# A change to a kernel

A Trainium2 kernel in raw Bass. Each change is traced through the code before it is run; then its result is given, and at the end why.

## The inputs

From the reference program:

~~~python
kernel_name = 'mk_gnn_resnorm_d4_gnn_r32_1d32cd'
~~~

The reference program's inputs, by name, type and shape:

~~~text
x: float32 [3125, 128]
src: int32 [50000]
dst: int32 [50000]
edge_attr_64: float32 [50000, 64]
edge_type_32: int32 [50000]
edge_type_8: int32 [50000]
edge_weight: float32 [50000]
node_type_16: int32 [3125]
L0_gnn_lin_neigh_w: float32 [3, 128, 128]
L0_gnn_lin_root_w: float32 [3, 128, 128]
L0_gnn_lin_root_b: float32 [3, 128]
L0_gnn_ln_w: float32 [3, 128]
L0_gnn_ln_b: float32 [3, 128]
L1_gnn_We1: float32 [64, 128]
L1_gnn_be1: float32 [128]
L1_gnn_We2: float32 [128, 128]
L1_gnn_be2: float32 [128]
L1_gnn_Wt: float32 [1, 128]
L1_gnn_bt: float32 [128]
L1_gnn_Wn1: float32 [256, 128]
L1_gnn_bn1: float32 [128]
L1_gnn_Wn2: float32 [128, 128]
L1_gnn_bn2: float32 [128]
L2_gnn_W1: float32 [8, 128, 128]
L2_gnn_Wl1: float32 [128, 128]
L2_gnn_b1: float32 [128]
L2_gnn_W2: float32 [8, 128, 128]
L2_gnn_Wl2: float32 [128, 128]
L2_gnn_b2: float32 [128]
L3_gnn_Wk: float32 [2, 16, 128, 128]
L3_gnn_Wq: float32 [2, 16, 128, 128]
L3_gnn_Wv: float32 [2, 16, 128, 128]
L3_gnn_Wa: float32 [2, 16, 128, 128]
L3_gnn_Watt: float32 [2, 8, 32, 16, 16]
L3_gnn_Wmsg: float32 [2, 8, 32, 16, 16]
L3_gnn_pri: float32 [2, 8, 32]
L3_gnn_skip: float32 [2, 16]
L3_gnn_ln_g: float32 [2, 128]
L3_gnn_ln_b: float32 [2, 128]
L3_gnn_ff_w: float32 [128, 128]
L3_gnn_ff_b: float32 [128]
~~~

## The kernel

This version passes the check below. Parts that the changes do not touch are left out, as marked.

~~~python
from contextlib import ExitStack
import itertools
import concourse.bass as bass
from concourse import mybir
ALU = mybir.AluOpType
ACT = mybir.ActivationFunctionType
AX = mybir.AxisListType
F32 = mybir.dt.float32
I32 = mybir.dt.int32
ds = bass.ds
P = 128
N = 3125
E = 50000
H = 128
NB = -(-N // P)
NP = NB * P
LAST = N - (NB - 1) * P
LAST_ROWS = 64
TABLE_NODES = (NB - 1) * P + LAST_ROWS
BANKS = -(-NB // 4)
U = 16
HALF = U // 2
QUADS = U // 4
TILES = 4 * -(-E // (4 * P))
STEPS = -(-(-(-E // P) + NB - 1) // U) * U
TRIPS = STEPS // U
ALL_QUADS = STEPS // 4
SHARE_TILES = 2 * 2 * ALL_QUADS
EDGE_TILES = -(-E // P)
TILE_QUADS = -(-EDGE_TILES // 4)
# ... lines 31 to 56 left out
        self.sem, self.base = sem, 0
    def at(self, count):
        return count + self.base
# ... lines 60 to 73 left out
def build(nc, A, out):
    ctx = ExitStack()
    with ctx:
        def sb(name, shape, dt=F32):
            return ctx.enter_context(nc.sbuf_tensor(name, shape, dt))
        def signal(name):
            return Signal(ctx.enter_context(nc.semaphore(name)))
        def dram(name, shape, dt=F32):
            return nc.dram_tensor(name, shape, dt, kind="Internal").ap()
        table = dram("table", [NP, H])
        table8 = dram("table8", [NP * R8, H])
        table32 = dram("table32", [TABLE_NODES * T32, 2 * H])
# ... lines 86 to 109 left out
        idx_s = sb("idx_s", [P, STEPS], I32)
        rsum = sb("rsum", [P, NB])
        deg = sb("deg", [P, NB])
        Xn = sb("Xn", [P, NB, H])
        Lx = sb("Lx", [P, NB, H])
        work = sb("work", [P, 3 * NP])
        XT, HF = work[:, 0:NP], work[:, 2 * NP:3 * NP]
        Hn = work[:, NP:2 * NP].rearrange("p (b f) -> p b f", f=H)
        deep = work[:, NP:NP + 4 * DEEP * P].rearrange("p (u e) -> p u e", e=P)
        link = sb("link", [P, GSTEPS * P + 1])
        grown = sb("grown", [1, 4, P])
        pos_i = sb("pos_i", [P, NB], I32)
        tile_type = sb("tile_type", [P, SORT_TILES], I32)
        onehot = sb("onehot", [P, U, P])
        red = sb("red", [P, 4, NB])
        wts = sb("wts", [P, 6, H])
        vecs = sb("vecs", [P, 16])
        bc = sb("bc", [P, 2, H])
        brow = sb("brow", [1, H])
        arena = sb("arena", [P, 23936])
        ring = arena[:, 23936 - RING * 2 * H:23936]
        arena_at = nc.sbuf_base - 4 * 23936
        ring_at = arena_at + 4 * (23936 - RING * 2 * H)
        ps = ctx.enter_context(nc.psum_tensor("ps", [P, 8, 512], F32))
        acc, misc = ps[:, 0:7, :], ps[:, 7, :]
        accf = acc.rearrange("p a b -> p (a b)")
        acc_nodes = accf[:, 0:NP].rearrange("p (b f) -> p b f", f=H)
        iota_ps, spare = misc[:, 0:P], accf[:, NP:NP + NB]
        quad_sums = misc[0:ALL_QUADS, :]
        loaded = signal("loaded")
        stored = signal("stored")
        consts = signal("consts")
        vdone = signal("vdone")
        pdone = signal("pdone")
        idx_ready = signal("idx_ready")
        placed = signal("placed")
        weights_in = signal("weights_in")
# ... lines 147 to 152 stand in the diff
        quad_done = signal("quad_done")
        turned = signal("turned")
        evac = signal("evac")
        made = signal("made")
        copied = signal("copied")
        mixed = signal("mixed")
        centred = signal("centred")
        squared = signal("squared")
        varied = signal("varied")
        rooted = signal("rooted")
        scaled = signal("scaled")
        node_in = [signal(f"node_in{b}") for b in range(NB)]
        group_in = [signal(f"group_in{g}") for g in range(SORT_TILES // 4)]
        group_out = [signal(f"group_out{r}") for r in range(6)]
        rows_ready = signal("rows_ready")
        ring_in = [signal(f"ring_in{u}") for u in range(HALF)]
        ring_out = [signal(f"ring_out{u}") for u in range(U)]
        edge_out = [signal(f"edge_out{u}") for u in range(2)]
        row_in = [signal(f"row_in{r}") for r in range(QUADS)]
        cols_turned = signal("cols_turned")
        cols_copied = signal("cols_copied")
        cols_stored = signal("cols_stored")
        summed = signal("summed")
        totals_out = signal("totals_out")
        members_made = signal("members_made")
        produced = signal("produced")
        weighed = signal("weighed")
        paired = signal("paired")
        row_below, row_split = arena[0:CROWS, 0:NB], arena[0:CROWS, 32:32 + NB]
        rows_before = arena[:, 64:64 + NB]
        count_c, thr_c, base_c, dd_c = (arena[0:NB, 100 + r:101 + r] for r in range(4))
        split_below = arena[0:NB, 128:128 + CCOLS]
        count_d, base_d, dd_d = (arena[0:NB, 544 + 32 * r:544 + 32 * r + NB] for r in range(3))
        dd_w = arena[0:NB, 640:640 + P]
        reached = arena[0:NB, 1024:1024 + STEPS]
        split_rows, blk_ps, delta_ps = acc[0:NB, 5, 0:CCOLS], acc[:, 6, 0:STEPS], acc[:, 5, 0:STEPS]
        dst_i = Hn[0:CROWS, 0:4, :].rearrange("p a b -> p (a b)").bitcast(I32)[:, 0:CCOLS]
# ... lines 190 to 229 left out
        with nc.Block() as block:
# ... lines 231 to 290 left out
            def _(dve):
# ... lines 292 to 346 left out
                ch(dve.tensor_scalar(slot_f, tile_f, float(EDGE_TILES - 1), None, ALU.min))
                ch(dve.tensor_scalar(turn_f, slot_f, float(RING), None, ALU.is_ge))
                for r in range(2, -(-EDGE_TILES // RING)):
# ... lines 350 to 363 left out
                    cols = STEPS if f in (1, 4) else TILES
                    ch(dve.tensor_copy(dests[f][:, 0:cols], acc[:, f, 0:cols]))
                ch(dve.tensor_scalar(dv_s[:, :], dl_s[:, :], 1.0, None, ALU.add))
                ch(dve.tensor_tensor(dl_s[:, :], dl_s[:, :], blk128, ALU.subtract))
                ch(dve.scalar_tensor_tensor(valid, dl_s[:, :], 0.0, valid, ALU.is_ge, ALU.mult))
                ch(dve.scalar_tensor_tensor(valid, dl_s[:, :], float(P), valid, ALU.is_lt, ALU.mult))
                ch(dve.tensor_tensor(dv_s[:, :], dv_s[:, :], valid, ALU.mult))
                ch(dve.scalar_tensor_tensor(dl_s[:, :], dl_s[:, :], 1.0, valid, ALU.add, ALU.mult))
                ch(dve.tensor_scalar(dl_s[:, :], dl_s[:, :], 1.0, None, ALU.subtract))
                ch(dve.tensor_copy(idx_s[:, 0:TILES], src_s[:, 0:TILES]))
                ch.close()
        loaded.base, stored.base, consts.base, made.base, turned.base, mixed.base, copied.base = 16, 64, 10, 5, 9, 1, 1
        def onehots(dve, weight, after=None, iota=None, home=onehot):
            depth = home.shape[1] // 4
            if iota is None:
                iota = iota_row[:, :]
            else:
                ch = Chain(dve, vdone)
                ch(dve.tensor_copy(iota, iota_row[:, :]))
                ch.close()
            def body(i, first):
                for q in range(QUADS):
                    n = i * QUADS + q
                    j = i * U + 4 * q
                    at = 4 * (n % depth)
                    if n >= depth:
                        dve.wait_ge(quad_done.sem, quad_done.at(n - depth + 1))
                    if weight is None:
                        is_dst = dve.tensor_tensor(home[:, at:at + 4, :], iota.unsqueeze(1).to_broadcast([P, 4, P]),
                                                   dl_s[:, ds(j, 4)].unsqueeze(2).to_broadcast([P, 4, P]), ALU.is_equal)
                    else:
                        for c in range(4):
                            is_dst = dve.tensor_scalar(home[:, at + c, :], iota, dl_s[:, ds(j + c, 1)], weight[:, ds(j + c, 1)],
                                                       ALU.is_equal, ALU.mult)
                    is_dst.then_inc(onehot_ready.sem, 1)
                    if after is not None:
                        after(i, q, first)
            trips(dve, body)
# ... lines 402 to 408 stand in the diff
            for t in range(EDGE_TILES):
# ... lines 410 to 421 stand in the diff
            regs, places = addresses(pe, blk_i[0:1, j:j + n], PSUM_AT, 0, (NB - 1) * P)
            return regs, [v // 4 for v in places]
        def step_slots(eng, j, n=U, behind=(0,)):
            regs, places = addresses(eng, slot_i[0:1, j:j + n], arena_at, 23936 - RING * 2 * H, 23936 - 2 * H)
            columns = [[(v + 4 * b) // 4 for v in places] for b in behind]
            return (regs, *columns)
        def step_need(eng, n):
            return eng.value_load(need_i[0:1, ds(n, 1)], min_val=1, max_val=TILE_QUADS)
        totals_sb = XT[0:ALL_QUADS, 1024:1536]
        by_quad = XT[0:ALL_QUADS, 0:STEPS].rearrange("p (c n) -> p c n", c=4)
        quad_block = XT[0:ALL_QUADS, 512:516]
        def quad_total(pe, n):
            mm = pe.matmul(quad_sums, picks[:, ALL_QUADS - n:2 * ALL_QUADS - n], deep[:, 4 * (n % DEEP):4 * (n % DEEP) + 4, :].rearrange("p c e -> p (c e)"),
                           start=(n == 0), stop=(n == ALL_QUADS - 1), skip_group_check=True)
            if n == ALL_QUADS - 1:
                mm.then_inc(summed.sem, 1)
        def take_totals(act):
            act.wait_ge(summed.sem, summed.at(1))
            act.activation(totals_sb, quad_sums, ACT.Copy).then_inc(totals_out.sem, 1)
        def add_totals(pe):
            pe.wait_ge(totals_out.sem, totals_out.at(1))
            for c in range(4):
                pe.matmul(spare, totals_sb[:, c * P:(c + 1) * P], members[0:ALL_QUADS, c, :], start=(c == 0), stop=(c == 3), skip_group_check=True)
        def quad_members(dve):
            ch = Chain(dve, vdone)
            ch(dve.tensor_tensor(by_quad, blk_i[0:ALL_QUADS, 0:STEPS].rearrange("p (n c) -> p c n", c=4),
                                 ident[0:ALL_QUADS, 0:ALL_QUADS].unsqueeze(1).to_broadcast([ALL_QUADS, 4, ALL_QUADS]), ALU.mult))
            ch(dve.tensor_reduce(quad_block, by_quad, AX.X, ALU.add))
            ch(dve.tensor_scalar(quad_block, quad_block, -float(PSUM_AT), 1.0 / (4 * P), ALU.add, ALU.mult))
            ch(dve.tensor_tensor(members[0:ALL_QUADS, :, :], iota_row[0:ALL_QUADS, 0:NB].unsqueeze(1).to_broadcast([ALL_QUADS, 4, NB]),
                                 quad_block.unsqueeze(2).to_broadcast([ALL_QUADS, 4, NB]), ALU.is_equal))
            dve.sem_inc(members_made.sem, 1)
            ch.close()
        def totals_over():
            summed.base += 1
            totals_out.base += 1
        def release_steps(dve, n):
            need = step_need(dve, n)
            dve.wait_ge(onehot_ready.sem, onehot_ready.at(n + 1))
            dve.wait_ge(arrived.sem, need + arrived.base)
            dve.sem_inc(step_ready.sem, 1)
        def quad_pass_over():
            onehot_ready.base += ALL_QUADS
            quad_done.base += ALL_QUADS
        def gather_pass_over():
# ... lines 467 to 473 stand in the diff
                if row is None:
                    pe.matmul(accf[:, a:b], ident[:, :], zeros[:, 0:b - a], start=True, stop=False, skip_group_check=True)
                else:
                    pe.matmul(accf[:, a:b].rearrange("p (b f) -> p b f", f=H), ones[0:1, :],
                              row.unsqueeze(1).to_broadcast([1, len(blocks), H]), start=True, stop=False, skip_group_check=True)
        def turn_nodes(pe, source, need):
            for k in range(BANKS):
                need(k)
                for b in span(k)[2]:
                    mm = pe.transpose(accf[:, b * P:(b + 1) * P],
                                      source[:, b, :] if len(source.shape) == 3 else source[:, b * P:(b + 1) * P], ident[:, :])
                mm.then_inc(turned.sem, 1)
        def normalise(ch, dve, src, dst):
            mean, var = red[:, 0, :], red[:, 1, :]
            def over(v):
                return v.unsqueeze(2).to_broadcast([P, NB, H])
            ch(dve.tensor_reduce(mean, src, AX.X, ALU.add))
            ch(dve.tensor_scalar(mean, mean, 1.0 / H, None, ALU.mult))
            dve.tensor_tensor(dst, src, over(mean), ALU.subtract).then_inc(centred.sem, 1)
            dve.wait_ge(squared.sem, squared.at(1))
            ch(dve.tensor_reduce(var, arena[:, 0:NP].rearrange("p (b f) -> p b f", f=H), AX.X, ALU.add))
            dve.tensor_scalar(var, var, 1.0 / H, EPS, ALU.mult, ALU.add).then_inc(varied.sem, 1)
            dve.wait_ge(rooted.sem, rooted.at(1))
            ch(dve.reciprocal(var, var))
            return dve.tensor_tensor(dst, dst, over(var), ALU.mult)
        def normalise_act(act, dst):
            act.wait_ge(centred.sem, centred.at(1))
            act.activation(arena[:, 0:NP], dst.rearrange("p b f -> p (b f)"), ACT.Square).then_inc(squared.sem, 1)
            act.wait_ge(varied.sem, varied.at(1))
            act.activation(red[:, 1, :], red[:, 1, :], ACT.Sqrt).then_inc(rooted.sem, 1)
        def normalised():
            for s in (centred, squared, varied, rooted):
                s.base += 1
        def residual_norm_phase(prepare=None):
            with nc.Block() as block:
                @block.scalar
                def _(act):
# ... lines 511 to 522 left out
        def table_phase(src, scale=1.0, bias=0.0, loads=(), w=None, row=None, index=None):
            with nc.Block() as block:
                @block.sync
                def _(sp):
                    load_phase_part(sp, loads)
                    if w is not None:
                        sp.wait_ge(copied.sem, copied.at(BANKS))
                        sp.dma_start(table.rearrange("(b p) f -> p b f", p=P),
# ... lines 531 to 542 left out
                                          row.unsqueeze(1).to_broadcast([1, len(blocks), H]), start=True, stop=False, skip_group_check=True)
                            for b in blocks:
                                mm = pe.matmul(accf[:, b * P:(b + 1) * P], XT[:, b * P:(b + 1) * P], w,
                                               start=(row is None), stop=True, skip_group_check=True)
                            mm.then_inc(made.sem, 1)
                @block.scalar
                def _(act):
                    act.wait_ge(loaded.sem, loaded.at(16 * len(loads)))
                    for k in range(BANKS):
                        a, b, _ = span(k)
                        act.wait_ge(turned.sem, turned.at(k + 1))
                        act.activation(XT[:, a:b], accf[:, a:b], ACT.Identity, scale=scale, bias=bias).then_inc(evac.sem, 1)
                @block.vector
                def _(dve):
                    ch = Chain(dve, vdone)
                    if index is not None:
                        ch(dve.scalar_tensor_tensor(w1_f, src_s[:, 0:TILES], float(index[1]), index[0][:, 0:TILES], ALU.mult, ALU.add))
                        ch(dve.tensor_copy(idx_s[:, 0:TILES], w1_f))
                    if w is not None:
                        for k in range(BANKS):
                            a, b, _ = span(k)
                            dve.wait_ge(made.sem, made.at(k + 1))
                            dve.tensor_copy(HF[:, a:b], accf[:, a:b]).then_inc(copied.sem, 1)
                    ch.close()
            loaded.base += 16 * len(loads)
            turned.base += BANKS
            evac.base += BANKS
            if w is not None:
                made.base += BANKS
                copied.base += BANKS
                stored.base += 16
        w1_f = arena[:, 7000:7000 + TILES]
        def aggregate_phase(tab, weight, root=None, row=None, sums=None, edges=None, ahead=None):
            with nc.Block() as block:
                @block.gpsimd
                def _(pool):
                    if ahead:
# ... lines 580 to 586 stand in the diff
                        ahead.vector(dve)
                    def then(i, q, first):
                        release_steps(dve, i * QUADS + q)
                        if edges:
                            edges.join(i, q, first)
                    onehots(dve, weight, then, iota=None if edges or sums else iota_ps, home=deep)
                    if sums:
                        quad_members(dve)
                    if edges:
                        edges.join_last(dve)
                @block.tensor
                def _(pe):
                    if ahead:
                        ahead.tensor(pe)
                    fill_rows(pe, row)
                    def root_product(b):
                        pe.matmul(accf[:, b * P:(b + 1) * P], XT[:, b * P:(b + 1) * P], root, start=False, stop=False, skip_group_check=True)
                    if edges:
                        pe.wait_ge(loaded.sem, loaded.at(16 * edges.LOADS))
                    def fetch(n):
                        if n >= ALL_QUADS:
                            return None
                        return step_blocks(pe, 4 * n, 8), step_slots(pe, 4 * n, 8)
                    held = [None]
                    def body(i, first):
                        if edges is None:
                            block_regs, blocks = step_blocks(pe, i * U)
                            slot_regs, slots = step_slots(pe, i * U)
                        elif first:
                            held[0] = fetch(0)
                        for u in range(U):
                            if u % 4 == 0:
                                if edges:
                                    edges.hidden(pe, i, u // 4, first)
                                if edges and u % 8 == 0:
                                    (block_regs, blocks), (slot_regs, slots) = held[0]
                                if sums:
# ... lines 624 to 626 left out
                            if u % 4 == 2 and edges:
                                if u % 8 == 2:
                                    held[0] = fetch(i * QUADS + u // 4 + 2)
                                edges.output(pe, i, u // 4, first)
                            o = deep[:, (i * U + u) % (4 * DEEP), :]
                            b, slot = (blocks[u % 8], slots[u % 8]) if edges else (blocks[u], slots[u])
# ... lines 633 to 638 left out
                            if edges and u % 8 == 7:
                                release(pe, block_regs + slot_regs)
                        if edges is None:
                            release(pe, block_regs + slot_regs)
                    trips(pe, body)
                    if edges:
                        edges.products_last(pe)
# ... lines 646 to 656 left out
                if edges:
                    @block.sync
                    def _(sp):
                        edges.transfers(sp)
                    @block.scalar
                    def _(act):
                        edges.activations(act)
# ... lines 664 to 669 left out
            if edges:
                edges.over()
# ... lines 672 to 846 left out
        def sp_table(sp):
            whole = table.rearrange("(b p) f -> p b f", p=P)
# ... lines 849 to 863 left out
        def act_squares(act, k, src, done, home=None):
            act.wait_ge(centred.sem, centred.at(done))
# ... lines 866 to 961 left out
                            for b in span(k)[2]:
                                inst = dve.scalar_tensor_tensor(Xn[:, b, :], Hn[:, b, :], red[:, 1, b:b + 1], Lx[:, b, :], ALU.mult, ALU.add)
                            ch(inst)
                            dve_mean(ch, dve, k, Xn, red)
                        dve_deviation(ch, dve, 2 * BANKS, 2)
                    for k in range(BANKS):
                        dve_scale(dve, k, src)
                        if last and k > 1:
                            dve_add_row(dve, k - 2, HF, lin_b[:, 0, :], k - 1, copied)
                    if last:
                        for k in range(BANKS - 2, BANKS):
                            dve_add_row(dve, k, HF, lin_b[:, 0, :], k + 1, copied)
                    else:
                        for k in range(BANKS):
                            dve_add_row(dve, k, root_v, lin_b[:, l + 1, :], BANKS + k + 1, None)
                    ch.close()
            loaded.base += 16 * len(loads)
            mixed.base += BANKS
            evac.base += BANKS
            scaled.base += BANKS
            for s in (centred, squared):
                s.base += BANKS * (2 if last else 1)
            for s in (varied, rooted):
                s.base += 2 if last else 1
            table_made(not last)
        first_level_phase()
        for l in range(L0):
            aggregate_phase(table, w_s, sums=(l == 0), edges=EdgeShare(l - 1) if l else None)
            level_phase(l)
        if STAGE >= 2:
            Wn2, bn2_bc = wts[:, 1, :], lin_b[:, 1, :]
            hidden = arena[:, 0:HALF * H].rearrange("p (r f) -> p r f", r=HALF)
            relu_h = arena[:, 2048:2048 + 4 * RELUS * H].rearrange("p (r f) -> p r f", r=4 * RELUS)
            with nc.Block() as block:
                @block.gpsimd
                def _(pool):
                    def freed(pool, n):
# ... lines 999 to 1005 stand in the diff
                    for k in range(TILE_QUADS):
                        if 4 * k >= RING:
                            sp.wait_ge(mixed.sem, mixed.at((4 * k - RING + 3 + NB - 1) // 4 + 1))
                        if k >= HALF:
                            sp.wait_ge(arrived.sem, arrived.at(k - HALF + 1))
                        sp.dma_start(pairs[:, 4 * k % RING:4 * k % RING + 4, H:2 * H],
                                     edge_part[4 * k:4 * k + 4, :, :].rearrange("t e f -> e t f")).then_inc(ring_in[k % HALF].sem, 16)
                @block.vector
                def _(dve):
                    def join(i, q, first):
                        if not (first and q < 2):
                            add(i * QUADS + q - 2, (q - 2) % QUADS, not (first and q < 4))
                    def add(n, q, reused):
                        r = 4 * (q % 2)
                        slot_regs, slots, partners = step_slots(dve, n * 4, 4, behind=(0, H))
                        dve.wait_ge(arrived.sem, step_need(dve, n) + arrived.base)
                        if reused:
                            dve.wait_ge(evac.sem, evac.at(n - 1))
                        for c in range(4):
                            sum_ = dve.tensor_tensor(hidden[:, r + c, :], arena[:, ds(slots[c], H)], arena[:, ds(partners[c], H)], ALU.add)
                        release(dve, slot_regs)
                        sum_.then_inc(mixed.sem, 1)
                    onehots(dve, None, join, home=deep)
                    for q in range(2, QUADS):
                        add(ALL_QUADS - QUADS + q, q, True)
                @block.scalar
                def _(act):
                    def body(i, first):
                        for q in range(QUADS):
                            n = i * QUADS + q
                            r = 4 * (q % 2)
                            act.wait_ge(mixed.sem, mixed.at(n + 1))
                            if n >= RELUS:
                                act.wait_ge(quad_done.sem, quad_done.at(n - RELUS + 1))
                            act.activation(relu_h[:, 4 * (n % RELUS):4 * (n % RELUS) + 4, :], hidden[:, r:r + 4, :], ACT.Relu).then_inc(evac.sem, 1)
                    trips(act, body)
                    take_totals(act)
                @block.tensor
                def _(pe):
# ... lines 1045 to 1049 left out
                    def body(i, first):
                        block_regs, blocks = step_blocks(pe, i * U)
                        for u in range(U):
# ... lines 1053 to 1057 left out
                            o, b = deep[:, (i * U + u) % (4 * DEEP), :], blocks[u]
                            mm = pe.matmul(accf[:, ds(b, P)], relu_h[:, (i * U + u) % (4 * RELUS), :], o,
# ... lines 1060 to 1204 left out
        if STAGE >= 3:
# ... lines 1206 to 1259 left out
            with nc.Block() as block:
# ... lines 1261 to 1298 left out
                def _(dve):
# ... lines 1300 to 1305 left out
                    ch(dve.tensor_copy(idx_s[:, 0:TILES], w1_f))
# ... lines 1307 to 1365 left out
        if STAGE >= 4:
# ... lines 1367 to 1396 left out
            vals = arena[:, 7600:7600 + U * H].rearrange("p (r f) -> p r f", r=U)
            msgs = arena[:, 9648:9648 + U * H].rearrange("p (r f) -> p r f", r=U)
# ... lines 1399 to 1409 left out
            def place_rows(pool, src, b):
                pool.indirect_dma_start(sorted_x, bass.IndirectOffsetOnAxis(ap=pos_i[:, b:b + 1], axis=0),
# ... lines 1412 to 1422 left out
            def by_type_phase(src, weights, sorted_y, layer=None, heard=False):
# ... lines 1424 to 1428 left out
                with nc.Block() as block:
# ... lines 1430 to 1452 left out
                    def _(pe):
                        regs = [pe.alloc_register(f"at_{next(loads)}") for n in range(SORT_TILES)]
                        for t in range(0, SORT_TILES, U):
                            part = regs[t:t + U]
# ... lines 1457 to 1526 left out
            def key_value_table_phase(columns):
                turned_cols = onehot[0:ALL_QUADS, 0:4, :].rearrange("p c e -> p (c e)")
                units = [(b, half, kv) for b in range(NB) for half in range(2) for kv in range(2)]
                with nc.Block() as block:
                    @block.gpsimd
                    def _(pool):
                        for b in range(NB):
                            pool.indirect_dma_start(kvq(b), None, sorted_kvq,
                                                    bass.IndirectOffsetOnAxis(ap=pos_i[:, b:b + 1], axis=0)).then_inc(node_in[b].sem, 16)
# ... lines 1536 to 1539 left out
                    def _(sp):
# ... lines 1541 to 1543 left out
                        for m in range(2 * NB):
# ... lines 1545 to 1548 left out
                            sp.dma_start(table32.rearrange("(n t) f -> n t f", t=T32)[b * P:b * P + rows, half * 16:(half + 1) * 16, :],
# ... lines 1550 to 1587 left out
                                act.wait_ge(turned.sem, turned.at(b + 1))
                                act.activation(key_ring[:, b % 2, :], ps[:, 0, 0:P], ACT.Copy).then_inc(rows_ready.sem, 1)
                            act.wait_ge(made.sem, made.at(n + 1))
                            if m >= 3 and kv == 0:
                                act.wait_ge(ring_out[m % 3].sem, ring_out[m % 3].at(16 * (m // 3)))
                            act.activation(rows32[:, m % 3, :, kv * H:kv * H + 64].rearrange("p t (g c) -> p g t c", g=2),
                                           ps[:, 4 * kv:4 * kv + 2, :].rearrange("p g (t c) -> p g t c", c=32), ACT.Copy).then_inc(evac.sem, 1)
                    @block.vector
                    def _(dve):
                        for n, (b, half, kv) in enumerate(units):
                            m = n // 2
                            if n % 4 == 0:
                                dve.wait_ge(turned.sem, turned.at(b + 1))
                                dve.tensor_copy(value_ring[:, b % 2, :], ps[:, 1, 0:P]).then_inc(scaled.sem, 1)
                            dve.wait_ge(made.sem, made.at(n + 1))
                            if m >= 3 and kv == 0:
                                dve.wait_ge(ring_out[m % 3].sem, ring_out[m % 3].at(16 * (m // 3)))
                            dve.tensor_copy(rows32[:, m % 3, :, kv * H + 64:(kv + 1) * H].rearrange("p t (g c) -> p g t c", g=2),
                                            ps[:, 4 * kv + 2:4 * kv + 4, :].rearrange("p g (t c) -> p g t c", c=32)).then_inc(copied.sem, 1)
                for s in (turned, rows_ready, scaled):
                    s.base += NB
                for s in (made, evac, copied):
                    s.base += len(units)
                for s in node_in:
                    s.base += 16
                for r in range(3):
                    ring_out[r].base += 16 * len(range(r, 2 * NB, 3))
            def score_phase():
                AHEAD = 7
                cols_ring = onehot[:, :, :].rearrange("p (r c) e -> p r (c e)", c=4)
                across_ring = deep.rearrange("p (r c) e -> p r (c e)", c=4)
                with nc.Block() as block:
                    @block.gpsimd
                    def _(pool):
                        stored_quads = [-1]
                        def freed(pool, n):
                            pool.wait_ge(mixed.sem, mixed.at(n + 1))
# ... lines 1625 to 1631 stand in the diff
                            for q in range(QUADS):
                                n = i * QUADS + q
                                if not first:
                                    sp.wait_ge(ring_out[q].sem, ring_out[q].at(64 * i))
                                slot_regs, slots = step_slots(sp, n * 4, 4, behind=(H,))
                                for s in slots:
                                    sp.lower_ap(arena[:, ds(s, H)])
                                sp.wait_ge(arrived.sem, step_need(sp, n) + arrived.base)
                                for c in range(4):
                                    sp.dma_start(values[ds(n * 4 + c, 1), :, :].rearrange("a e f -> (a e) f"),
                                                 arena[:, ds(slots[c], H)]).then_inc(ring_out[q].sem, 16)
                                release(sp, slot_regs)
                        trips(sp, body)
                        for q in range(QUADS):
                            sp.wait_ge(ring_out[q].sem, ring_out[q].at(64 * TRIPS))
                    @block.scalar
                    def _(act):
                        for n in range(ALL_QUADS):
                            if n >= QUADS:
                                act.wait_ge(onehot_ready.sem, onehot_ready.at(n - QUADS + 1))
                            act.dma_start(cols_ring[:, n % QUADS, :], col_rows[n, :].partition_broadcast(P)).then_inc(row_in[n % QUADS].sem, 16)
                    @block.vector
                    def _(dve):
                        def across(n):
                            dve.wait_ge(row_in[n % QUADS].sem, row_in[n % QUADS].at(16 * (n // QUADS + 1)))
                            if n >= DEEP:
                                dve.wait_ge(made.sem, made.at(n - DEEP + 1))
                            dve.tensor_scalar(across_ring[:, n % DEEP, :], cols_ring[:, n % QUADS, :], node_no[:, 0:1], None,
                                              ALU.is_equal).then_inc(onehot_ready.sem, 1)
                        def multiply(n):
                            slot_regs, slots = step_slots(dve, n * 4, 4)
                            dve.wait_ge(arrived.sem, step_need(dve, n) + arrived.base)
                            dve.wait_ge(made.sem, made.at(n + 1))
                            if n >= 2:
                                dve.wait_ge(copied.sem, copied.at(n - 1))
                            for c in range(4):
                                product = dve.tensor_tensor(prod[:, n % 2, c, :], arena[:, ds(slots[c], H)], ps[:, n % 8, c * P:(c + 1) * P], ALU.mult)
                            product.then_inc(mixed.sem, 1)
                            release(dve, slot_regs)
                        def reduce(n):
                            dve.wait_ge(mixed.sem, mixed.at(n + 1))
                            dve.tensor_reduce(score[:, 4 * n:4 * n + 4, :].rearrange("p s h -> p (s h)"),
                                              prod[:, n % 2, :, :].rearrange("p s (h o) -> p (s h) o", o=HS), AX.X, ALU.add).then_inc(copied.sem, 1)
                        for n in range(AHEAD):
                            across(n)
                        for n in range(ALL_QUADS):
                            if n + AHEAD < ALL_QUADS:
                                across(n + AHEAD)
                            multiply(n)
                            if n > 0:
                                reduce(n - 1)
                        reduce(ALL_QUADS - 1)
                    @block.tensor
                    def _(pe):
                        Qn_flat = Qn.rearrange("p b f -> p (b f)")
                        for n in range(ALL_QUADS):
                            if n % QUADS == 0:
                                block_regs, blocks = step_blocks(pe, n * 4)
                                for b in blocks:
                                    pe.lower_ap(Qn_flat[:, ds(b, P)])
                            pe.wait_ge(onehot_ready.sem, onehot_ready.at(n + 1))
                            if n >= 8:
                                pe.wait_ge(mixed.sem, mixed.at(n - 7))
                            for c, b in enumerate(blocks[n % QUADS * 4:n % QUADS * 4 + 4]):
                                mm = pe.matmul(ps[:, n % 8, c * P:(c + 1) * P], across_ring[:, n % DEEP, c * P:(c + 1) * P],
                                               Qn_flat[:, ds(b, P)], start=True, stop=True)
                            mm.then_inc(made.sem, 1)
                            if n % QUADS == QUADS - 1:
                                release(pe, block_regs)
# ... lines 1701 to 1707 stand in the diff
                    s.base += ALL_QUADS
                for s in ring_out[0:QUADS]:
                    s.base += 64 * TRIPS
            def softmax_phase():
                wide = arena[:, 14256:14256 + STEPS * HEADS].rearrange("p (g x) -> p g x", g=GSTEPS)
                with nc.Block() as block:
                    @block.vector
                    def _(dve):
                        ch = Chain(dve, vdone)
                        for g0, g1 in ((0, 12), (12, GSTEPS)):
                            dve.tensor_tensor(wide.rearrange("p g (c h) -> p g c h", h=HEADS)[:, g0:g1, :, :],
                                              score.rearrange("p (c g) h -> p g c h", g=GSTEPS)[:, g0:g1, :, :],
                                              keep[:, :].rearrange("p (c g) -> p g c", g=GSTEPS)[:, g0:g1, :].unsqueeze(3).to_broadcast([P, g1 - g0, CHUNKS, HEADS]),
                                              ALU.min).then_inc(mixed.sem, 1)
                        dve.wait_ge(turned.sem, turned.at(7))
                        turned_scores = accf[:, 0:LINKS]
                        rev = slice(None, None, -1)
                        out_f = rows[:, 4, :].rearrange("p (c h) -> p h c", h=HEADS)
                        out_b = rows[:, 5, :].rearrange("p (c h) -> p h c", h=HEADS)
                        in_f = rows[:, 2, :].rearrange("p (h c) -> p h c", h=HEADS)
                        in_b = rows[:, 3, :].rearrange("p (h c) -> p h c", h=HEADS)
                        def scan_f(links, first, op, data=scan_in):
                            return dve.tensor_tensor_scan(ahead, links[:, 0:LINKS], data, first, ALU.min, op)
                        def scan_b(links, first, op, data=scan_in):
                            return dve.tensor_tensor_scan(behind[:, rev], links[:, 1:LINKS + 1][:, rev], data[:, rev], first, ALU.min, op)
                        def carries(whole, none, op):
                            ch(dve.tensor_copy(rows[:, 0, :].rearrange("p (h c) -> p h c", h=HEADS), misc[0:1, P:2 * P].rearrange("p (c h) -> p h c", h=HEADS)))
                            ch(dve.tensor_copy(rows[:, 1, :].rearrange("p (h c) -> p h c", h=HEADS),
                                               misc[0:1, 2 * P:3 * P].rearrange("p (c h) -> p h c", h=HEADS)[:, :, rev]))
                            for r in range(2):
                                ch(dve.tensor_tensor_scan(rows[:, 2 + r, :], whole[:, r, :], rows[:, r, :], none, ALU.min, op))
                                ch(dve.memset(rows[:, 4 + r, :], none))
                            ch(dve.tensor_copy(out_f[:, :, 1:CHUNKS], in_f[:, :, 0:CHUNKS - 1]))
                            dve.tensor_copy(out_b[:, :, rev][:, :, 1:CHUNKS], in_b[:, :, 0:CHUNKS - 1]).then_inc(copied.sem, 1)
                        ch(scan_f(link, -BIG, ALU.max, turned_scores))
                        scan_b(link, -BIG, ALU.max, turned_scores).then_inc(copied.sem, 1)
                        ch(dve.tensor_scalar(join, link[:, :], TINY, None, ALU.max))
# ... lines 1745 to 1802 left out
            def message_phase():
                with nc.Block() as block:
                    @block.sync
                    def _(sp):
                        def body(i, first):
                            for q in range(QUADS):
                                if not first:
                                    sp.wait_ge(mixed.sem, mixed.at(i * QUADS + q - 3))
                                sp.dma_start(vals[:, 4 * q:4 * q + 4, :],
                                             values[ds(i * U + 4 * q, 4), :, :].rearrange("a e f -> e a f")).then_inc(ring_in[q].sem, 16)
                        trips(sp, body)
                    @block.scalar
                    def _(act):
                        def body(i, first):
                            for q in (1, 3):
# ... lines 1818 to 1820 left out
                                for c in range(4):
                                    act.activation(apart[:, q // 2, c, :], iota_row[:, :], ACT.Square, scale=-1.0,
                                                   bias=dl_s[:, ds(i * U + 4 * q + c, 1)]).then_inc(squared.sem, 1)
# ... lines 1824 to 1827 left out
                    def _(dve):
                        def body(i, first):
                            for q in range(QUADS):
                                n = i * QUADS + q
                                j = i * U + 4 * q
# ... lines 1833 to 1844 left out
                    def _(pe):
                        fill_rows(pe, None)
                        def body(i, first):
                            block_regs, blocks = step_blocks(pe, i * U)
# ... lines 1849 to 1868 left out
            for l in range(2):
                kvq_weights = [[A["L3_gnn_Wk"][n], A["L3_gnn_Wv"][n], A["L3_gnn_Wq"][n]] for n in range(2)]
                if l == 0:
                    with nc.Block() as block:
# ... lines 1873 to 1892 left out
                        def _(dve):
# ... lines 1894 to 1903 left out
                            ch(dve.tensor_copy(idx_s[:, 0:TILES], w1_f))
# ... lines 1905 to 1915 left out
                with nc.Block() as block:
# ... lines 1917 to 1920 left out
                    def _(pool):
                        for b in range(NB):
                            pool.indirect_dma_start(hf_nodes[:, b, :], None, sorted_a,
                                                    bass.IndirectOffsetOnAxis(ap=pos_i[:, b:b + 1], axis=0)).then_inc(node_in[b].sem, 16)
# ... lines 1925 to 2045 left out
def kernel(**inputs):
# ... lines 2047 to 2050 left out
    ints = np.stack([a["src"], a["dst"], a["edge_type_32"], a["edge_type_8"]], axis=1)
# ... lines 2052 to 2085 left out
~~~

## The check

Each version is built for the chip and then run in the instruction-level simulator with its race detector on. The run must end, and the outputs must be finite and agree with the reference within bounds. A version can fail by a data race, a semaphore race, a deadlock, NaN or inf, wrong values, a read of memory that it has not written, or a refusal by the build. The simulator fills memory that was never written with NaN and refuses most reads of bytes that still belong to an earlier tile.

## Change 1, to the kernel above

~~~diff
--- before.py
+++ after.py
@@ -147,6 +147,7 @@
         fetched = signal("fetched")
         go = signal("go")
         gathered = [signal(f"gathered{u}") for u in range(U)]
+        fourth = [signal(f"fourth{u}") for u in range(U)]
         arrived = signal("arrived")
         onehot_ready = signal("onehot_ready")
         step_ready = signal("step_ready")
@@ -402,7 +403,9 @@
         def gathers(pool, tab, width, freed, joins=None, rest=4):
             handed = [0]
             def hand_over(k):
-                pool.wait_ge(gathered[k % U].sem, gathered[k % U].at(64 * (k // U) + 16 * min(4, EDGE_TILES - 4 * k)))
+                pool.wait_ge(gathered[k % U].sem, gathered[k % U].at(48 * (k // U) + 16 * min(3, EDGE_TILES - 4 * k)))
+                if 4 * k + 3 < EDGE_TILES:
+                    pool.wait_ge(fourth[k % U].sem, fourth[k % U].at(16 * (k // U) + 16))
                 if joins is not None:
                     joins(pool, k)
                 pool.sem_inc(arrived.sem, 1)
@@ -410,12 +413,14 @@
                 if t % 4 == 0 and t >= RING:
                     freed(pool, (t - RING + 3 + NB - 1) // 4)
                 pool.indirect_dma_start(ring[:, ds(t % RING * 2 * H, width)], None, tab,
-                                        bass.IndirectOffsetOnAxis(ap=idx_s[:, t:t + 1], axis=0)).then_inc(gathered[t // 4 % U].sem, 16)
+                                        bass.IndirectOffsetOnAxis(ap=idx_s[:, t:t + 1], axis=0)).then_inc((fourth if t % 4 == 3 else gathered)[t // 4 % U].sem, 16)
                 if t % 4 == 3:
-                    done = t // 4 + 1
-                    for k in range(handed[0], done if done % rest == 0 else done - 1):
-                        hand_over(k)
-                        handed[0] = k + 1
+                    k = t // 4
+                    if k > 0:
+                        hand_over(k - 1)
+                        handed[0] = k
+                    if (k + 1) % rest == 0:
+                        pool.wait_ge(gathered[k % U].sem, gathered[k % U].at(48 * (k // U) + 48))
             for k in range(handed[0], TILE_QUADS):
                 hand_over(k)
         def step_blocks(pe, j, n=U):
@@ -467,7 +472,8 @@
             quad_pass_over()
             arrived.base += TILE_QUADS
             for k in range(TILE_QUADS):
-                gathered[k % U].base += 16 * min(4, EDGE_TILES - 4 * k)
+                gathered[k % U].base += 16 * min(3, EDGE_TILES - 4 * k)
+                fourth[k % U].base += 16 * (4 * k + 3 < EDGE_TILES)
         def fill_rows(pe, row):
             for k in range(BANKS):
                 a, b, blocks = span(k)
@@ -580,7 +586,7 @@
                         ahead.gpsimd(pool)
                     def freed(pool, n):
                         pool.wait_ge(quad_done.sem, quad_done.at(n + 1))
-                    gathers(pool, tab, H, freed, rest=2 if edges else 4)
+                    gathers(pool, tab, H, freed, rest=1 if edges else 2)
                 @block.vector
                 def _(dve):
                     if ahead:
@@ -999,7 +1005,7 @@
                         pool.wait_ge(mixed.sem, mixed.at(n + 1))
                     def joins(pool, k):
                         pool.wait_ge(ring_in[k % HALF].sem, ring_in[k % HALF].at(16 * (k // HALF + 1)))
-                    gathers(pool, table, H, freed, joins, rest=4)
+                    gathers(pool, table, H, freed, joins, rest=2)
                 @block.sync
                 def _(sp):
                     pairs = ring.rearrange("p (r c) -> p r c", c=2 * H)
@@ -1625,7 +1631,7 @@
                             for m in range(stored_quads[0] + 1, n + 1):
                                 pool.wait_ge(ring_out[m % QUADS].sem, ring_out[m % QUADS].at(64 * (m // QUADS + 1)))
                             stored_quads[0] = n
-                        gathers(pool, table32, 2 * H, freed, rest=4)
+                        gathers(pool, table32, 2 * H, freed, rest=2)
                     @block.sync
                     def _(sp):
                         def body(i, first):
@@ -1701,7 +1707,8 @@
                 onehot_ready.base += ALL_QUADS
                 arrived.base += TILE_QUADS
                 for q in range(TILE_QUADS):
-                    gathered[q % U].base += 16 * min(4, EDGE_TILES - 4 * q)
+                    gathered[q % U].base += 16 * min(3, EDGE_TILES - 4 * q)
+                    fourth[q % U].base += 16 * (4 * q + 3 < EDGE_TILES)
                 for s in row_in:
                     s.base += 16 * TRIPS
                 for s in (mixed, made, copied):
~~~

### Trace

1. Hunks in order.
- Hunk 1 adds 16 semaphores, `fourth0` to `fourth15`.
- Hunk 2 changes the wait in `hand_over(k)` to 48 per lap on `gathered[k % U]`, plus 16 per lap on `fourth[k % U]` when `4 * k + 3 < EDGE_TILES`.
- Hunk 3 sends the increment of every tile with `t % 4 == 3` to `fourth`. After each full quad k it hands over k-1, and at rest points it waits only on `gathered[k % U]`.
- Hunk 4 changes the base updates in `gather_pass_over`.
- Hunks 5, 6 and 7 change `rest`: 1 or 2 in `aggregate_phase`, 2 in the edge phase, 2 in `score_phase`.
- Hunk 8 changes the base updates in `score_phase`.
- No buffer, PSUM bank or shape changes.

2. Constants. `EDGE_TILES` = ceil(50000/128) = 391, and `TILE_QUADS` = 98. `NB` = 25, `STEPS` = 416, `ALL_QUADS` = 104, `U` = 16. Quad 97 holds tiles 388, 389 and 390 and so has no fourth tile. `RING` stands in lines left out.

3. Hunk 1, semaphore count. The printed signals are 10 up to `go`, 16 `gathered`, 14 from `arrived` to `scaled`, 25 `node_in`, `SORT_TILES // 4` of `group_in`, 6 `group_out`, 1 `rows_ready`, 8 `ring_in`, 16 `ring_out`, 2 `edge_out`, 4 `row_in` and 9 more. That is 111 plus `group_in`. With 16 more it is 127 plus `group_in`, against the 256 hardware semaphores the Trainium skill gives in its quick reference. `SORT_TILES` is left out, and so is any reservation by the runtime, so the margin is not exactly known.

4. First trips of `gathers`. Tiles 0, 1 and 2 each add 16 to `gathered[0]`, reaching 48, and tile 3 adds 16 to `fourth[0]`.
- At t=3, k=0 and nothing is handed over. With `rest=1` the queue waits for `gathered[0]` >= 48, and all three producers are already issued. With `rest=2` it goes on.
- At t=7, k=1: `hand_over(0)` waits for `gathered[0]` >= 48 and `fourth[0]` >= 16. Both totals can be reached only when every contributor has finished in full. `arrived` rises to 1 and `handed[0]` = 1. With either rest, `gathered[1]` >= 48 follows.

5. Middle trip. Quad 16 uses index 0 again. Its tiles 64, 65 and 66 take `gathered[0]` from 48 to 96, and tile 67 takes `fourth[0]` to 32. Could a completion of quad 16 help meet the wait for quad 0? `hand_over(0)` ran at t=7, long before tile 64 was issued, so it cannot. `hand_over(16)` runs at t=71 and waits for 48*1+48 = 96 and 16*1+16 = 32. The DMA page warns that a shared semaphore may pass an intermediate threshold early. Here each threshold equals the sum of everything issued on that semaphore, so no intermediate value is used.

6. Last trips. At t=387, k=96: `hand_over(95)` runs and `handed[0]` = 96. (96+1) % 2 = 1, so only `rest=1` waits, on `gathered[0]` at 48*6+48 = 336. Index 0 has received quads 0, 16, ..., 96, seven of them, hence 336. Tiles 388 to 390 go to `gathered[1]`. The closing loop hands over 96 and 97. For 97, `gathered[1]` must reach 48*6+16*3 = 336, with quads 1 to 97 giving seven times 48. The `fourth` test is 391 < 391, false, and no such increment exists. `arrived` ends at 98.

7. Does a fourth tile left in flight at a rest point ever escape? The rest wait raises no `arrived`, so no consumer learns of that quad there. Its `arrived` comes only from `hand_over`, which waits on both semaphores. At most two whole quads, 8 gathers, are outstanding, as in the non-rest places of the old loop. At the end nothing is outstanding, which also covers later rewrites of `idx_s`.

8. Ring reuse. Gather t writes the slot of t-RING after `freed`. The readers that `freed` names had waited for `arrived`, and `arrived` followed the old gather's completion. The chain now passes through `fourth` for the slots with t % 4 == 3, and `hand_over` contains that wait. Write after write and write after read are both ordered.

9. Deadlock. At former rest points the newest quad was handed over at once; now it is held. At tile t, a multiple of 4, quads 0 to t/4-2 are handed, so `arrived` = t/4-1. `freed` waits for step quad n = (t-RING+27)//4 to finish. A step never names a tile above its own number, so n needs at most n+1 quads. The condition n+1 <= t/4-1 holds when (27-RING)//4 <= -2, that is, for `RING` of 32 or more. `RING` itself is unseen. The old loop had this same lag at t = 4, 8 and 12 mod 16, and with `rest=2` at 4 mod 8, so the general bound is the one those trips already needed. The new trips add no larger lag.

10. Edge phase with `joins`. `hand_over(k-1)` waits for `ring_in` of k-1. The sync queue issues pair k-1 after `arrived` >= k-1-HALF+1 = k-8 and after `mixed`, whose need is that of step 9 at t = 4(k-1). By then `arrived` is k-1, since quads up to k-2 have been handed. The pair load does not depend on quad k-1's own arrival, so no cycle closes. The rest wait has only issued gathers behind it.

11. `score_phase`. `freed` waits for `mixed` and for `ring_out` of m up to n. The stores behind `ring_out` wait for the same `step_need`, within the bound of step 9. The sync queue's own waits look at older stores. This also closes.

12. Bases. In hunk 4, index 0 gains 7*48 = 336 on `gathered` and 7*16 = 112 on `fourth`. Index 1 gains 336 and 96. Index 2 holds six quads and gains 288 and 96. These equal the real increments. Hunk 8 repeats the same sums under q. The second pass therefore waits on `gathered[1]` at 336+48 and `fourth[1]` at 96+16, both correct. The closing code of the edge phase is in lines left out; whether it uses `gather_pass_over` cannot be read here.

13. Names and operands. `(fourth if t % 4 == 3 else gathered)[t // 4 % U]` picks a `Signal`, and `.sem` exists on it. The new local `k` in `gathers` does not disturb `hand_over`, where k is a parameter. A DMA increment remains 16. The multiplication by a Boolean gives 0 or 16.

14. Weighing. No fault was found. The riskiest new access is the consumer's read of a fourth tile's slot, left in flight across a rest. It is closed by `pool.wait_ge(fourth[k % U].sem, ...)` ahead of `pool.sem_inc(arrived.sem, 1)`. The remaining doubt is unseen base bookkeeping and the unseen `RING`. The forecast is that the version passes.

Verdict before the run: it passes the check (chance of passing: 88 in 100).

### Result

The version passed the check. It also gave the right result on a Trainium2 chip.

## Why change 1 passed

A near version failed with a semaphore race:

~~~text
SemaphoreRace: Pool (I-514) waits for semaphore $111 gathered1 >= 48, which can be met by Pool (I-500) (incremented it to 16), Pool (I-503) (incremented it to 32), Pool (I-506) (incremented it to 48) and also by Pool (I-503) (incremented it to 32), Pool (I-506) (incremented it to 48), Pool (I-509) (incremented it to 64): on hardware the wait may pass after either.
~~~

From that version to this one:

~~~diff
--- before.py
+++ after.py
@@ -148,4 +148,5 @@
         go = signal("go")
         gathered = [signal(f"gathered{u}") for u in range(U)]
+        fourth = [signal(f"fourth{u}") for u in range(U)]
         arrived = signal("arrived")
         onehot_ready = signal("onehot_ready")
@@ -403,5 +404,7 @@
             handed = [0]
             def hand_over(k):
-                pool.wait_ge(gathered[k % U].sem, gathered[k % U].at(64 * (k // U) + 16 * min(4, EDGE_TILES - 4 * k)))
+                pool.wait_ge(gathered[k % U].sem, gathered[k % U].at(48 * (k // U) + 16 * min(3, EDGE_TILES - 4 * k)))
+                if 4 * k + 3 < EDGE_TILES:
+                    pool.wait_ge(fourth[k % U].sem, fourth[k % U].at(16 * (k // U) + 16))
                 if joins is not None:
                     joins(pool, k)
@@ -411,5 +414,5 @@
                     freed(pool, (t - RING + 3 + NB - 1) // 4)
                 pool.indirect_dma_start(ring[:, ds(t % RING * 2 * H, width)], None, tab,
-                                        bass.IndirectOffsetOnAxis(ap=idx_s[:, t:t + 1], axis=0)).then_inc(gathered[t // 4 % U].sem, 16)
+                                        bass.IndirectOffsetOnAxis(ap=idx_s[:, t:t + 1], axis=0)).then_inc((fourth if t % 4 == 3 else gathered)[t // 4 % U].sem, 16)
                 if t % 4 == 3:
                     k = t // 4
@@ -418,5 +421,5 @@
                         handed[0] = k
                     if (k + 1) % rest == 0:
-                        pool.wait_ge(gathered[k % U].sem, gathered[k % U].at(64 * (k // U) + 48))
+                        pool.wait_ge(gathered[k % U].sem, gathered[k % U].at(48 * (k // U) + 48))
             for k in range(handed[0], TILE_QUADS):
                 hand_over(k)
@@ -470,5 +473,6 @@
             arrived.base += TILE_QUADS
             for k in range(TILE_QUADS):
-                gathered[k % U].base += 16 * min(4, EDGE_TILES - 4 * k)
+                gathered[k % U].base += 16 * min(3, EDGE_TILES - 4 * k)
+                fourth[k % U].base += 16 * (4 * k + 3 < EDGE_TILES)
         def fill_rows(pe, row):
             for k in range(BANKS):
@@ -1704,5 +1708,6 @@
                 arrived.base += TILE_QUADS
                 for q in range(TILE_QUADS):
-                    gathered[q % U].base += 16 * min(4, EDGE_TILES - 4 * q)
+                    gathered[q % U].base += 16 * min(3, EDGE_TILES - 4 * q)
+                    fourth[q % U].base += 16 * (4 * q + 3 < EDGE_TILES)
                 for s in row_in:
                     s.base += 16 * TRIPS
~~~

The place most likely to break is the partial wait, which lets a quad's fourth gather stay in flight. In the near version all four gathers of a quad incremented one semaphore, and the rest wait asked for 48 of 64. The message names it: `gathered1 >= 48` can be met by I-500, I-503 and I-506, or by I-503, I-506 and I-509. Any three of four fill the count.

This version sends tile `t % 4 == 3` to `fourth` through `(fourth if t % 4 == 3 else gathered)`. At `gathered[k % U].at(48 * (k // U) + 48)`, exactly three increments per lap have been issued on that semaphore, so one set meets the wait.

`hand_over` then waits for both semaphores before `pool.sem_inc(arrived.sem, 1)`, so no consumer reads a fourth tile early. The bases follow the split: index 0 gains 336 and 112, index 1 gains 336 and 96.

The deciding rule is the message's: one set of increments must be able to meet a wait. The Trainium skill's DMA page agrees that shared counts can fill early and that an intermediate value does not say which bytes landed. In the near version `hand_over` still waited for the full 64 before `arrived`, so the raced wait likely only paced the queue; its effect on a chip was not run.

The trace in hindsight. The forecast was right. Steps 4 and 5 decided it: each threshold equals everything issued on its semaphore, and index 0 is handed over at t=7, before tile 64. Step 6's end counts and step 12's bases recount correctly. Step 9's bound holds when `RING` is at least 32, but `RING` is left out, so steps 8 to 11 lean on it; step 3 lacks `SORT_TILES`, and step 12 lacks the edge phase's closing lines. The simulator pass settles that the build accepts the semaphore count and that no deadlock or base mismatch occurs there; the chip run gave the right result.

To carry over. When a wait is loosened to cover part of a group of DMAs, check that the threshold equals everything yet issued on that semaphore, or that each increment it leaves out is ordered after those it counts. If part stays in flight, check that there is a full wait before any consumer is released and, where that part is not ordered after the counted increments, that it has its own semaphore and its own bases.
